# A change to a kernel

A Trainium2 kernel in raw Bass. Each change is traced through the code before it is run; then its result is given, and at the end why.

## The inputs

From the reference program:

~~~python
kernel_name = 'mk_conv_seq_d4_conv_nchw1024_r4_b827c9'
~~~

The reference program's inputs, by name, type and shape:

~~~text
x: float32 [1, 256, 32, 32]
L0_conv_mask: float32 [1, 4, 8, 8]
L0_conv_w1: float32 [64, 64, 1, 1]
L0_conv_w2: float32 [64, 16, 3, 3]
L0_conv_w3: float32 [256, 16, 1, 1]
L1_conv_w1: float32 [64, 256, 1, 1]
L1_conv_gn1_scale: float32 [64]
L1_conv_gn1_bias: float32 [64]
L1_conv_w_off: float32 [27, 64, 3, 3]
L1_conv_b_off: float32 [27]
L1_conv_w2: float32 [64, 64, 3, 3]
L1_conv_gn2_scale: float32 [64]
L1_conv_gn2_bias: float32 [64]
L1_conv_w3: float32 [256, 64, 1, 1]
L1_conv_gn3_scale: float32 [256]
L1_conv_gn3_bias: float32 [256]
L2_conv_w1: float32 [64, 256, 1, 1]
L2_conv_b1: float32 [64]
L2_conv_w_off: float32 [18, 64, 3, 3]
L2_conv_b_off: float32 [18]
L2_conv_w2: float32 [64, 64, 3, 3]
L2_conv_b2: float32 [64]
L2_conv_w3: float32 [256, 64, 1, 1]
L2_conv_b3: float32 [256]
L3_conv_theta_w: float32 [16, 256]
L3_conv_theta_b: float32 [16]
L3_conv_phi_w: float32 [16, 256]
L3_conv_phi_b: float32 [16]
L3_conv_g_w: float32 [16, 256]
L3_conv_g_b: float32 [16]
L3_conv_w_w: float32 [256, 16]
L3_conv_w_b: float32 [256]
L3_conv_bn_gamma: float32 [256]
L3_conv_bn_beta: float32 [256]
~~~

## The kernel

This version passes the check below.

~~~python
from contextlib import ExitStack
import concourse.bass as bass
from concourse import mybir
F32 = mybir.dt.float32
F32R = mybir.dt.float32r
I32 = mybir.dt.int32
ALU = mybir.AluOpType
ACT = mybir.ActivationFunctionType
P = 128
C = 256
CT = C // P
H = W = 32
N = H * W
HALF = N // 2
TILES = N // P
ROWS = P // W
HID = 64
TAPS = 9
TAPSETS = 6
DENSE = 2
GTAPS = TAPS - DENSE
PAIRS = GTAPS // 2
CHUNKS = DENSE * TILES
PARTS = [(0, 4), (4, GTAPS)]
UNITS = len(PARTS) * TILES
LAG = 3
BESIDE = [0, 0, 0, 1, 1, 1, 1, 2, 1, 2, 1, 1, 2, 1, 2, 0]
PREPARE = [(-1, -1, 0), (3, 4, 5)]
HRING = 3
SRING = 4
CORNERS = 4
PATCH = CORNERS * HID
PW = W + 2
GROUPS0 = 4
G0 = HID // GROUPS0
D = 16
EPS = 1e-5
MAGIC = 1.5 * 2.0 ** 23
SLOT = 32
RUN = N // P
RING = 5
TPAD = H
FIRST = [("w1c", CT * G0), ("w1m", CT * GROUPS0), ("mask", 64), ("w2c", TAPSETS * G0),
         ("w2m", GROUPS0), ("w3c", HID), ("w3m", GROUPS0), ("ident", P)]
SECOND = [("g2", P), ("g8", P), ("base", 3 * TILES * TAPS), ("dbase", 3 * CHUNKS), ("sel", 3 * DENSE),
          ("b1w1", CT * HID), ("b1off", TAPS * 27), ("b1boff", 27), ("b1w2", (PAIRS + 1) * HID), ("b1wd", DENSE * HID), ("b1w3", C),
          ("gn1s", 1), ("gn1b", 1), ("gn2s", 1), ("gn2b", 1), ("gn3s", CT), ("gn3b", CT),
          ("b2w1", CT * HID), ("b2off", TAPS * 18), ("b2boff", 18), ("b2w2", (PAIRS + 1) * HID), ("b2wd", DENSE * HID), ("b2w3", C),
          ("b2b1", 1), ("b2b2", 1), ("b2b3", CT),
          ("pgw", CT * 2 * D), ("pgb", 2 * D), ("thw", CT * D), ("thb", 1), ("www", C),
          ("bns", CT), ("bnb", CT)]
B_C1 = 0
B_OM = 2
B_ST = [4, 2]
B_W4 = 3
B_OFF = 4
B_V = 0
B_D = 5
D_BANKS = 3
B_C3 = 4
def width(fields):
    return sum(n for _, n in fields)
def conv_chain(nc, x_in, first_in, second_in, wb_in, grid_in, out):
    with ExitStack() as ctx:
        def sb(name, shape, dt=F32):
            return ctx.enter_context(nc.sbuf_tensor(name, shape, dt))
        def sem(name):
            return ctx.enter_context(nc.semaphore(name))
        x0 = sb("x0", [P, CT, N])
        x1 = sb("x1", [P, CT, N])
        x2 = sb("x2", [P, CT, N])
        x3 = x1
        yo = x0
        first = sb("first", [P, width(FIRST)])
        second = sb("second", [P, width(SECOND)])
        fld = {}
        for tile, fields in ((first, FIRST), (second, SECOND)):
            at = 0
            for name, n in fields:
                fld[name] = tile[:, at:at + n]
                at += n
        ident = fld["ident"]
        mask_x = sb("mask_x", [P, 8, W])
        mask = sb("mask", [P, N])
        w1bd = sb("w1bd", [P, CT, 2, GROUPS0, G0])
        w2bd = sb("w2bd", [P, TAPSETS, GROUPS0, G0])
        w3bd = sb("w3bd", [HID, GROUPS0, HID])
        pad = sb("pad", [P, PW, PW])
        feat = sb("feat", [HID, N + RUN])
        split = sb("split", [P, PW, PW], F32R)
        offw = [sb(f"offw{b}", [P, TAPS, 4, SLOT], F32R) for b in range(2)]
        om_sb = sb("om_sb", [2 * SLOT + 2, N])
        m0 = sb("m0", [P, N])
        hid = 3 * [sb("hid", [HID, N])]
        feat_t = sb("feat_t", [P, RUN + 1, HID])
        bias_pos = [sb(f"bias_pos{b}", [P, 3, TILES, TAPS]) for b in range(2)]
        pos = sb("pos", [P, 3, TILES * TAPS])
        low = sb("low", [P, 2, TILES * TAPS])
        row_y = sb("row_y", [P, TILES * TAPS])
        dist = sb("dist", [P, 2, TILES * TAPS])
        absd = sb("absd", [P, 2, 2, TILES * TAPS])
        hat = sb("hat", [P, 2, 2, TILES * TAPS])
        sig = sb("sig", [P, TILES * TAPS])
        hat_m = sb("hat_m", [P, 2, TILES * TAPS])
        idx = [sb(f"idx{b}", [P, TILES * TAPS], I32) for b in range(2)]
        G = sb("G", [P, RING, GTAPS, PATCH])
        GW = sb("GW", [P, CORNERS, GTAPS, HID])
        GA = sb("GA", [P, 2, 2, GTAPS, HID])
        dbias = [sb(f"dbias{b}", [P, 3, DENSE, TILES]) for b in range(2)]
        sel = sb("sel", [2 * SLOT + 2, DENSE, 3, P])
        V = sb("V", [P, TILES, DENSE, HID])
        near_x = sb("near_x", [P, N])
        hat_x = sb("hat_x", [P, DENSE, N])
        mod_x = m0
        pos_y = sb("pos_y", [P, DENSE, N])
        near_y = sb("near_y", [P, 2, N])
        hat_y_own = sb("hat_y", [P, 2, N])
        hat_y = [hat_y_own[:, 0], hat_y_own[:, 1],
                 pad[:].rearrange("p y x -> p (y x)")[:, 0:N]]
        S_own = sb("S", [P, SRING - 1, N])
        S = [S_own[:, n] for n in range(SRING - 1)] + [mask[:]]
        sT = sb("sT", [P, 2, PAIRS + 1, P])
        st = sb("st", [P, CT, 2, 6])
        mv = sb("mv", [P, CT, 2])
        gm = sb("gm", [P, CT, 2])
        var = sb("var", [P, CT])
        rstd = sb("rstd", [P, CT])
        sc = sb("sc", [P, CT])
        nb = sb("nb", [P, CT])
        zeros = sb("zeros", [TPAD, P])
        half_neg = sb("half_neg", [P, CT])
        pg = sb("pg", [P, TILES, 2 * D])
        th = sb("th", [2 * D, N])
        mt = sb("mt", [D, D])
        at_w = sb("at_w", [D + 1, C])
        ps = ctx.enter_context(nc.psum_tensor("ps", [P, 8, 512], F32))
        table = [nc.dram_tensor(f"table{b}", (TPAD + N, PATCH), F32, kind="Internal").ap()
                 for b in range(2)]
        s_first, s_second, s_wb = sem("s_first"), sem("s_second"), sem("s_wb")
        s_x = [sem(f"s_x{t}") for t in range(CT)]
        s_zero = sem("s_zero")
        s_const = sem("s_const")
        s_mask = sem("s_mask")
        s_wbd = sem("s_wbd")
        s_d = sem("s_d")
        s_c1 = [sem(f"s_c1_{b}") for b in range(3)]
        s_pad = [sem(f"s_pad{b}") for b in range(3)]
        s_hi = [sem(f"s_hi{b}") for b in range(3)]
        s_lo = [sem(f"s_lo{b}") for b in range(3)]
        s_bpos = sem("s_bpos")
        s_offw = sem("s_offw")
        s_omA = sem("s_omA")
        s_omc = sem("s_omc")
        s_c2 = [sem(f"s_c2_{b}") for b in range(3)]
        s_hid = [sem(f"s_hid{b}") for b in range(3)]
        s_c3 = [sem(f"s_c3_{b}") for b in range(3)]
        s_t = [sem(f"s_t{b}") for b in range(3)]
        s_xa = [sem(f"s_xa{b}") for b in range(3)]
        s_xd = [sem(f"s_xd{b}") for b in range(3)]
        s_mv = sem("s_mv")
        s_gm = sem("s_gm")
        s_var = sem("s_var")
        s_pow = sem("s_pow")
        s_sb = sem("s_sb")
        s_tr = sem("s_tr")
        s_om = sem("s_om")
        s_ftA, s_ftD = sem("s_ftA"), sem("s_ftD")
        s_tab = [sem(f"s_tab{b}") for b in range(2)]
        s_pos, s_idx, s_dist, s_abs = sem("s_pos"), sem("s_idx"), sem("s_dist"), sem("s_abs")
        s_hat, s_sig, s_w4 = sem("s_hat"), sem("s_sig"), sem("s_w4")
        s_gather = [[[sem(f"s_gather{b}_{t}_{part}") for part in range(len(PARTS))]
                     for t in range(TILES)] for b in range(2)]
        s_gw = sem("s_gw")
        s_ga = sem("s_ga")
        s_grid = sem("s_grid")
        s_sel = sem("s_sel")
        s_dbias = sem("s_dbias")
        s_V = sem("s_V")
        s_full = [sem(f"s_full{n}") for n in range(D_BANKS)]
        s_free = [sem(f"s_free{n}") for n in range(D_BANKS)]
        s_nx = sem("s_nx")
        s_hx = sem("s_hx")
        s_hxm = sem("s_hxm")
        s_ny = sem("s_ny")
        s_hy = sem("s_hy")
        s_S = sem("s_S")
        s_dense = sem("s_dense")
        s_st = sem("s_st")
        s_sT = sem("s_sT")
        s_pgm, s_pg = sem("s_pgm"), sem("s_pg")
        s_thm, s_th = sem("s_thm"), sem("s_th")
        s_mtm, s_mt, s_atm, s_at = sem("s_mtm"), sem("s_mt"), sem("s_atm"), sem("s_at")
        s_wy, s_fin, s_yo, s_out = sem("s_wy"), sem("s_fin"), sem("s_yo"), sem("s_out")
        block = ctx.enter_context(nc.Block())
        def half(ap, h):
            return ap[:, h * HALF:(h + 1) * HALF]
        def interior(h, upper):
            p0, r0 = (HID, 0) if upper else (0, 1)
            r0 += h * H // 2
            return pad[p0:p0 + HID, r0:r0 + H // 2, 1:1 + W]
        def half_rows(h):
            return slice(1 + h * H // 2, 1 + (h + 1) * H // 2)
        def as_rows(ap):
            return ap.rearrange("p (y x) -> p y x", x=W)
        def quarter(m, h):
            return ps[:, B_C3 + 2 * m + h, :]
        def chunks_at(u):
            return range(sum(BESIDE[:u]), sum(BESIDE[:u + 1]))
        def prepared_at(u, b):
            return [(i, axis) for i in range(DENSE) for axis in range(3 - b)
                    if PREPARE[i][axis] == u]
        QUARTERS = [(h, m) for h in range(2) for m in range(CT)]
        order = [(b, i, axis, h) for b in range(2) for i in range(DENSE)
                 for axis in range(3 - b) for h in range(2)]
        def turn(*which):
            return order.index(which) % D_BANKS, order.index(which) // D_BANKS
        def table_view(tab, row, side):
            return tab[row:row + N, side * P:(side + 1) * P].rearrange("(p j) e -> p j e", j=RUN)
        def table_source():
            ap = feat_t[:, 0:RUN, :]
            return bass.AP(ap.tensor, ap.offset, [list(ap.ap[0]), [HID, RUN], [1, 2 * HID]])
        @block.sync
        def _(sp):
            sp.dma_start(first[:], first_in).then_inc(s_first, 16)
            sp.dma_start(x0[:, 1, :], x_in[1]).then_inc(s_x[1], 16)
            sp.dma_start(second[:], second_in).then_inc(s_second, 16)
            sp.dma_start(at_w[D:D + 1, :], wb_in).then_inc(s_wb, 16)
            sp.dma_start(om_sb[2 * SLOT:, :], grid_in).then_inc(s_grid, 16)
            sp.wait_ge(s_zero, 1)
            for b in range(2):
                sp.dma_start(table[b][0:TPAD, 0:P], zeros[:]).then_inc(s_tab[b], 16)
                sp.dma_start(table[b][N:N + TPAD, P:PATCH], zeros[:]).then_inc(s_tab[b], 16)
            for b in range(2):
                sp.wait_ge(s_ftA, b + 1)
                sp.wait_ge(s_ftD, b + 1)
                sp.dma_start(table_view(table[b], TPAD, 0), table_source()).then_inc(s_tab[b], 16)
            for q, (h, m) in enumerate(QUARTERS):
                if q % 2 == 0:
                    sp.wait_ge(s_yo, q + 1)
                    sp.dma_start(half(out[m], h), half(yo[:, m, :], h)).then_inc(s_out, 16)
            sp.wait_ge(s_out, 16 * len(QUARTERS))
        @block.gpsimd
        def _(pool):
            pool.memset(zeros[:], 0.0).then_inc(s_zero, 1)
            pool.memset(pad[:], 0.0).then_inc(s_const, 1)
            pool.memset(split[:].bitcast(F32), 0.0).then_inc(s_const, 1)
            for b in range(2):
                pool.memset(offw[b][:].bitcast(F32), 0.0).then_inc(s_const, 1)
            pool.memset(feat[:, N:], 0.0).then_inc(s_const, 1)
            pool.memset(half_neg[:], -0.5).then_inc(s_const, 1)
            pool.memset(th[:], 1.0).then_inc(s_const, 1)
            pool.wait_ge(s_first, 16)
            m8 = fld["mask"].rearrange("p (y x) -> p y x", x=8)
            pool.tensor_copy(mask_x[:].rearrange("p y (x r) -> p (y x) r", r=4),
                             fld["mask"][:, :, None].to_broadcast([P, 64, 4])).then_inc(s_mask, 1)
            pool.wait_ge(s_mask, 1)
            pool.tensor_copy(mask[:].rearrange("p (y r x) -> p y r x", r=4, x=W),
                             mask_x[:, :, None, :].to_broadcast([P, 8, 4, W])).then_inc(s_mask, 1)
            def power(norm, p, m):
                pool.wait_ge(s_var, norm)
                pool.tensor_tensor(rstd[0:p, 0:m], var[0:p, 0:m], half_neg[0:p, 0:m],
                                   ALU.pow).then_inc(s_pow, 1)
            def gathers(b):
                pool.wait_ge(s_tab[b], 64)
                for t in range(TILES):
                    done = b * TILES + t
                    if t % (TILES // 2) == 0:
                        pool.wait_ge(s_idx, 2 * b + t // (TILES // 2) + 1)
                    if done >= RING:
                        pool.wait_ge(s_gw, len(PARTS) * (done - RING + 1))
                    for k in range(GTAPS):
                        n = t * TAPS + k
                        pool.indirect_dma_start(
                            out=G[:, done % RING, k, :], out_offset=None, in_=table[b],
                            in_offset=bass.IndirectOffsetOnAxis(ap=idx[b][:, n:n + 1], axis=0),
                        ).then_inc(s_gather[b][t][int(k >= PARTS[1][0])], 16)
            power(1, HID, 1)
            gathers(0)
            power(2, HID, 1)
            power(3, P, CT)
            gathers(1)
            power(4, P, CT)
        @block.vector
        def _(dve):
            steps = [0]
            def then(ins):
                steps[0] += 1
                ins.then_inc(s_d, 1)
                dve.wait_ge(s_d, steps[0])
            def channel_stats(norm, p, m):
                for i in range(m):
                    then(dve.bn_aggr(mv[0:p, i, :], st[0:p, i, :, :].rearrange("p a b -> p (a b)")))
                for i in range(m):
                    ins = dve.scalar_tensor_tensor(out=mv[0:p, i, 1:2], in0=mv[0:p, i, 0:1],
                                                   scalar=mv[0:p, i, 0:1], in1=mv[0:p, i, 1:2],
                                                   op0=ALU.mult, op1=ALU.add)
                    ins.then_inc(s_mv, 1) if i == m - 1 else then(ins)
            def scale_bias(norm, p, m, stats, gamma, beta):
                dve.wait_ge(s_pow, norm)
                then(dve.tensor_tensor(sc[0:p, 0:m], rstd[0:p, 0:m], gamma, ALU.mult))
                then(dve.tensor_tensor(nb[0:p, 0:m], stats, sc[0:p, 0:m], ALU.mult))
                dve.tensor_tensor(nb[0:p, 0:m], beta, nb[0:p, 0:m], ALU.subtract).then_inc(s_sb, 1)
                dve.wait_ge(s_sb, norm)
            def group_norm(norm, p, m, gamma, beta):
                dve.wait_ge(s_gm, norm)
                then(dve.tensor_copy(gm[0:p, 0:m, :],
                                     ps[0:p, B_OM, 0:2 * m].rearrange("p (m s) -> p m s", s=2)))
                then(dve.tensor_tensor(var[0:p, 0:m], gm[0:p, 0:m, 0], gm[0:p, 0:m, 0], ALU.mult))
                then(dve.tensor_tensor(var[0:p, 0:m], gm[0:p, 0:m, 1], var[0:p, 0:m], ALU.subtract))
                dve.tensor_scalar(var[0:p, 0:m], var[0:p, 0:m], EPS, None, ALU.add).then_inc(s_var, 1)
                scale_bias(norm, p, m, gm[0:p, 0:m, 0], gamma, beta)
            dve.wait_ge(s_first, 16)
            w1c = fld["w1c"].rearrange("p (t o) -> p t o", t=CT)
            w1m = fld["w1m"].rearrange("p (t g) -> p t g", t=CT)
            for twice in range(2):
                dve.tensor_tensor(w1bd[:, :, twice],
                                  w1c[:, :, None, :].to_broadcast([P, CT, GROUPS0, G0]),
                                  w1m[:, :, :, None].to_broadcast([P, CT, GROUPS0, G0]),
                                  ALU.mult).then_inc(s_wbd, 1)
            w2c = fld["w2c"].rearrange("p (t o) -> p t o", t=TAPSETS)
            dve.tensor_tensor(w2bd[:], w2c[:, :, None, :].to_broadcast([P, TAPSETS, GROUPS0, G0]),
                              fld["w2m"][:, None, :, None].to_broadcast([P, TAPSETS, GROUPS0, G0]),
                              ALU.mult).then_inc(s_wbd, 1)
            dve.tensor_tensor(w3bd[:], fld["w3c"][0:HID, None, :].to_broadcast([HID, GROUPS0, HID]),
                              fld["w3m"][0:HID, :, None].to_broadcast([HID, GROUPS0, HID]),
                              ALU.mult).then_inc(s_wbd, 1)
            dve.wait_ge(s_mask, 2)
            dve.wait_ge(s_const, 7)
            for h in range(2):
                dve.wait_ge(s_c1[0], h + 1)
                then(dve.tensor_tensor(half(m0, h), ps[:, B_C1 + h, :], half(mask, h), ALU.mult))
                for upper in range(2):
                    p0 = HID * upper
                    dve.scalar_tensor_tensor(out=interior(h, upper),
                                             in0=as_rows(half(m0[p0:p0 + HID], h)), scalar=0.0,
                                             in1=as_rows(half(mask[p0:p0 + HID], h)),
                                             op0=ALU.max, op1=ALU.mult).then_inc(s_pad[0], 1)
            dve.wait_ge(s_second, 16)
            base = fld["base"].rearrange("p (a t k) -> p a t k", a=3, k=TAPS)
            dve.tensor_copy(sel[:].rearrange("p d a q -> p (d a) q"),
                            fld["sel"][0:2 * SLOT + 2, :, None]
                            .to_broadcast([2 * SLOT + 2, 3 * DENSE, P])).then_inc(s_sel, 1)
            dbase = fld["dbase"].rearrange("p (a d t) -> p a d t", a=3, d=DENSE)
            for b in range(2):
                bo = fld[f"b{b + 1}boff"].rearrange("p (a k) -> p a k", k=TAPS)
                dve.tensor_tensor(dbias[b][:, 0:3 - b], dbase[:, 0:3 - b],
                                  bo[:, 0:3 - b, GTAPS:, None].to_broadcast([P, 3 - b, DENSE, TILES]),
                                  ALU.add).then_inc(s_dbias, 1)
                n = (3 - b) * TAPS
                for a in range(3 - b):
                    dve.tensor_tensor(bias_pos[b][:, a], base[:, a],
                                      bo[:, a, None, :].to_broadcast([P, TILES, TAPS]),
                                      ALU.add).then_inc(s_bpos, 1)
                w = fld[f"b{b + 1}off"].rearrange("p (t o) -> p t o", o=n)
                then(dve.tensor_copy(offw[b][:, :, 0, 0:n], w))
                dve.tensor_tensor(offw[b][:, :, 1, 0:n], w, offw[b][:, :, 0, 0:n].bitcast(F32),
                                  ALU.subtract).then_inc(s_offw, 1)
            for h in range(2):
                dve.wait_ge(s_c2[0], h + 1)
                dve.scalar_tensor_tensor(out=half(hid[0], h), in0=ps[0:HID, B_OM + h, :], scalar=0.0,
                                         in1=half(mask[0:HID], h), op0=ALU.max,
                                         op1=ALU.mult).then_inc(s_hid[0], 1)
            for q, (h, m) in enumerate(QUARTERS):
                if m:
                    dve.wait_ge(s_c3[0], q + 1)
                    dve.tensor_scalar(half(x1[:, m, :], h), quarter(m, h), 0.0, None,
                                      ALU.max).then_inc(s_xd[0], 1)
            def split_image(b):
                for h in range(2):
                    rows = slice(1 + h * H // 2, 1 + (h + 1) * H // 2)
                    src = as_rows(half(feat, h))
                    dve.wait_ge(s_pad[b], h + 1)
                    hi = split[0:HID, rows, 1:1 + W]
                    dve.tensor_copy(hi, src).then_inc(s_hi[b], 1)
                    dve.wait_ge(s_hi[b], h + 1)
                    dve.tensor_tensor(split[HID:P, rows, 1:1 + W], src, hi.bitcast(F32),
                                      ALU.subtract).then_inc(s_lo[b], 1)
            def sampling(b):
                axes = 3 - b
                dve.wait_ge(s_tr, b + 1)
                dve.tensor_copy(feat_t[:, RUN, :], ps[:, B_C1 + 1, 0:HID]).then_inc(s_ftD, 1)
                if b:
                    dve.wait_ge(s_w4, 1)
                if not b:
                    dve.wait_ge(s_bpos, 5)
                for h in range(2):
                    om = (ps[:, B_OM + h, 0:TILES * SLOT]
                          .rearrange("p (t s o) -> p t s o", s=2, o=SLOT))
                    tiles = slice(h * TILES // 2, (h + 1) * TILES // 2)
                    n = slice(h * TILES // 2 * TAPS, (h + 1) * TILES // 2 * TAPS)
                    dve.wait_ge(s_om, 2 * b + h + 1)
                    out_pos = pos[:, 0:axes, n].rearrange("p a (t k) -> p t a k", k=TAPS)
                    for part, other in enumerate((bias_pos[b][:, 0:axes, tiles]
                                                  .rearrange("p a t k -> p t a k"), out_pos)):
                        dve.tensor_tensor(
                            out_pos,
                            om[:, :, part, 0:axes * TAPS].rearrange("p t (a k) -> p t a k", k=TAPS),
                            other, ALU.add).then_inc(s_pos, 1)
                        dve.wait_ge(s_pos, 4 * b + 2 * h + part + 1)
                    then(dve.tensor_scalar(low[:, :, n], pos[:, 0:2, n], -0.5, 0.0, ALU.add, ALU.max))
                    then(dve.tensor_scalar(low[:, :, n], low[:, :, n], MAGIC, MAGIC + W - 2,
                                           ALU.add, ALU.min))
                    then(dve.tensor_scalar(row_y[:, n], low[:, 1, n], MAGIC - TPAD // W, float(W),
                                           ALU.subtract, ALU.mult))
                    dve.scalar_tensor_tensor(out=idx[b][:, n], in0=low[:, 0, n], scalar=MAGIC,
                                             in1=row_y[:, n], op0=ALU.subtract,
                                             op1=ALU.add).then_inc(s_idx, 1)
                dve.scalar_tensor_tensor(out=dist[:], in0=low[:], scalar=MAGIC, in1=pos[:, 0:2],
                                         op0=ALU.subtract, op1=ALU.subtract).then_inc(s_dist, 1)
                dve.wait_ge(s_hat, b + 1)
                hy = hat[:, :, 1, :]
                if b == 0:
                    dve.wait_ge(s_sig, 1)
                    then(dve.tensor_tensor(hat_m[:], hat[:, :, 1, :],
                                           sig[:, None, :].to_broadcast([P, 2, TILES * TAPS]), ALU.mult))
                    hy = hat_m[:]
                w4 = ps[:, B_W4, 0:TILES * TAPS * CORNERS].rearrange("p (n y x) -> p n y x", x=2, y=2)
                hx = hat[:, :, 0, :]
                dve.tensor_tensor(
                    w4, hx.rearrange("p r n -> p n r")[:, :, None, :].to_broadcast([P, TILES * TAPS, 2, 2]),
                    hy.rearrange("p r n -> p n r")[:, :, :, None].to_broadcast([P, TILES * TAPS, 2, 2]),
                    ALU.mult).then_inc(s_w4, 1)
                dve.wait_ge(s_w4, b + 1)
            def modulate(i):
                dve.wait_ge(s_hx, i + 1)
                for h in range(2):
                    n, count = turn(0, i, 2, h)
                    dve.wait_ge(s_free[n], count + 1)
                dve.tensor_tensor(hat_x[:, i], hat_x[:, i], mod_x[:], ALU.mult).then_inc(s_hxm, 1)
                dve.wait_ge(s_hxm, i + 1)
            def positions_y(b, u):
                for i, axis in prepared_at(u, b):
                    if axis == 1:
                        for h in range(2):
                            n, count = turn(b, i, 1, h)
                            dve.wait_ge(s_full[n], count + 1)
                            dve.tensor_copy(half(pos_y[:, i], h), ps[:, B_D + n, :]).then_inc(s_free[n], 1)
            def weigh(b):
                positions_y(b, -1)
                for h in range(2):
                    dve.wait_ge(s_V, 2 * b + h + 1)
                    dve.tensor_copy(half(V[:].rearrange("p t d e -> p (t d e)"), h),
                                    ps[:, B_V + h, :])
                for u in range(UNITS):
                    for c in chunks_at(u + 1):
                        cd = b * CHUNKS + c
                        if c % TILES == 0:
                            if b == 0:
                                modulate(c // TILES)
                            else:
                                dve.wait_ge(s_hx, DENSE + c // TILES + 1)
                        dve.wait_ge(s_hy, cd + 1)
                        if cd >= SRING:
                            dve.wait_ge(s_dense, cd - SRING + 1)
                        dve.tensor_tensor(S[cd % SRING], hat_y[cd % HRING], hat_x[:, c // TILES],
                                          ALU.mult).then_inc(s_S, 1)
                    t, part = divmod(u, len(PARTS))
                    k0, k1 = PARTS[part]
                    done = b * UNITS + u
                    w = ps[:, B_W4, (t * TAPS + k0) * CORNERS:(t * TAPS + k1) * CORNERS]
                    dve.wait_ge(s_gather[b][t][part], 16 * (k1 - k0))
                    if done >= 2:
                        dve.wait_ge(s_ga, done - 1)
                    dve.tensor_tensor(
                        GW[:, :, k0:k1].rearrange("p c k e -> p k c e"),
                        G[:, (b * TILES + t) % RING, k0:k1].rearrange("p k (c e) -> p k c e", e=HID),
                        w.rearrange("p (k c) -> p k c", c=CORNERS)[:, :, :, None]
                        .to_broadcast([P, k1 - k0, CORNERS, HID]), ALU.mult).then_inc(s_gw, 1)
                    dve.wait_ge(s_gw, done + 1)
                    if done >= 4:
                        dve.wait_ge(s_st, done - 3)
                    dve.tensor_tensor(GA[:, t % 2, :, k0:k1], GW[:, 0:2, k0:k1], GW[:, 2:4, k0:k1],
                                      ALU.add).then_inc(s_ga, 1)
                    positions_y(b, u)
            for h in range(2):
                dve.wait_ge(s_c1[1], h + 1)
                then(dve.bn_stats(st[0:HID, 0, h, :], ps[0:HID, B_C1 + h, :]))
            channel_stats(1, HID, 1)
            group_norm(1, HID, 1, fld["gn1s"][0:HID], fld["gn1b"][0:HID])
            split_image(1)
            sampling(0)
            weigh(0)
            for h in range(2):
                dve.wait_ge(s_c2[1], h + 1)
                then(dve.bn_stats(st[0:HID, 0, h, :], ps[0:HID, B_C1 + h, :]))
            channel_stats(2, HID, 1)
            group_norm(2, HID, 1, fld["gn2s"][0:HID], fld["gn2b"][0:HID])
            for q, (h, m) in enumerate(QUARTERS):
                dve.wait_ge(s_c3[1], q + 1)
                then(dve.bn_stats(st[:, m, h, :], quarter(m, h)))
            channel_stats(3, P, CT)
            group_norm(3, P, CT, fld["gn3s"], fld["gn3b"])
            for h, m in QUARTERS:
                dve.scalar_tensor_tensor(out=half(x2[:, m, :], h), in0=quarter(m, h),
                                         scalar=sc[:, m:m + 1], in1=half(x1[:, m, :], h),
                                         op0=ALU.mult, op1=ALU.add).then_inc(s_t[1], 1)
            split_image(2)
            sampling(1)
            weigh(1)
            for q, (h, m) in enumerate(QUARTERS):
                if m:
                    dve.wait_ge(s_c3[2], q + 1)
                    dve.tensor_scalar(half(x3[:, m, :], h), quarter(m, h), fld["b2b3"][:, m:m + 1], 0.0,
                                      ALU.add, ALU.max).then_inc(s_xd[2], 1)
            dve.wait_ge(s_pgm, 1)
            dve.tensor_tensor(pg[:], ps[:, B_OM, 0:TILES * 2 * D].rearrange("p (t e) -> p t e", e=2 * D),
                              fld["pgb"][:, None, :].to_broadcast([P, TILES, 2 * D]),
                              ALU.add).then_inc(s_pg, 1)
            dve.wait_ge(s_mtm, 1)
            dve.tensor_scalar(mt[:], ps[0:D, B_W4, 0:D], 1.0 / N, None, ALU.mult).then_inc(s_mt, 1)
            dve.wait_ge(s_atm, 1)
            dve.tensor_copy(at_w[0:D, :], ps[0:D, B_W4, 0:C]).then_inc(s_at, 1)
            for q, (h, m) in enumerate(QUARTERS):
                dve.wait_ge(s_wy, q + 1)
                then(dve.bn_stats(st[:, m, h, :], quarter(m, h)))
            for m in range(CT):
                then(dve.bn_aggr(mv[:, m, :], st[:, m, :, :].rearrange("p a b -> p (a b)")))
            dve.tensor_scalar(var[:], mv[:, :, 1], EPS, None, ALU.add).then_inc(s_var, 1)
            scale_bias(4, P, CT, mv[:, :, 0], fld["bns"], fld["bnb"])
            for q, (h, m) in enumerate(QUARTERS):
                dve.wait_ge(s_fin, q + 1)
                dve.tensor_tensor(half(yo[:, m, :], h), half(yo[:, m, :], h), half(x3[:, m, :], h),
                                  ALU.add).then_inc(s_yo, 1)
        @block.scalar
        def _(act):
            act.dma_start(x0[:, 0, :], x_in[0]).then_inc(s_x[0], 16)
            for q, (h, m) in enumerate(QUARTERS):
                if not m:
                    act.wait_ge(s_c3[0], q + 1)
                    act.activation(half(x1[:, m, :], h), quarter(m, h), ACT.Relu).then_inc(s_xa[0], 1)
            def features(b, scale, bias):
                for h in range(2):
                    act.activation(half(feat, h), ps[0:HID, B_C1 + h, :], ACT.Relu,
                                   scale=scale, bias=bias).then_inc(s_pad[b], 1)
            def sampling(b):
                act.wait_ge(s_tr, b + 1)
                act.activation(feat_t[:, 0:RUN, :], ps[:, B_C1, :].rearrange("p (j e) -> p j e", e=HID),
                               ACT.Copy).then_inc(s_ftA, 1)
                act.wait_ge(s_ftA, b + 1)
                act.wait_ge(s_ftD, b + 1)
                act.dma_start(table_view(table[b], 0, 1), table_source()).then_inc(s_tab[b], 16)
                for h in range(2):
                    act.wait_ge(s_omc, 2 * b + h + 1)
                    act.activation(half(om_sb[0:2 * SLOT], h), ps[0:2 * SLOT, B_OFF + h, :],
                                   ACT.Copy).then_inc(s_omA, 1)
                if b == 0:
                    act.wait_ge(s_pos, 4)
                    act.activation(sig[:], pos[:, 2], ACT.Sigmoid).then_inc(s_sig, 1)
                act.wait_ge(s_dist, b + 1)
                for r in range(2):
                    act.activation(absd[:, r], dist[:], ACT.Abs, bias=float(r)).then_inc(s_abs, 1)
                act.wait_ge(s_abs, 2 * b + 2)
                act.activation(hat[:], absd[:], ACT.Relu, scale=-1.0, bias=1.0).then_inc(s_hat, 1)
            def prepare_x(b, i):
                done = b * DENSE + i
                if b:
                    act.wait_ge(s_S, (i + 1) * TILES)
                if done:
                    act.wait_ge(s_hx, done)
                for h in range(2):
                    n, count = turn(b, i, 0, h)
                    act.wait_ge(s_full[n], count + 1)
                    act.activation(half(near_x, h), ps[:, B_D + n, :], ACT.Abs,
                                   bias=dbias[b][:, 0, i, 0:1]).then_inc(s_free[n], 1)
                for h in range(2):
                    n, count = turn(b, i, 0, h)
                    act.wait_ge(s_free[n], count + 1)
                act.activation(hat_x[:, i], near_x[:], ACT.Relu, scale=-1.0, bias=1.0).then_inc(s_hx, 1)
            def prepare_modulation(b, i):
                if i:
                    act.wait_ge(s_hxm, i)
                for h in range(2):
                    n, count = turn(b, i, 2, h)
                    act.wait_ge(s_full[n], count + 1)
                    act.activation(half(mod_x, h), ps[:, B_D + n, :], ACT.Sigmoid,
                                   bias=dbias[b][:, 2, i, 0:1]).then_inc(s_free[n], 1)
            def prepare(b, u):
                for i, axis in prepared_at(u, b):
                    if axis == 0:
                        prepare_x(b, i)
                    if axis == 2:
                        prepare_modulation(b, i)
            def chunk(b, c):
                cd = b * CHUNKS + c
                if c % TILES == 0:
                    for h in range(2):
                        n, count = turn(b, c // TILES, 1, h)
                        act.wait_ge(s_free[n], count + 1)
                if cd >= 2:
                    act.wait_ge(s_hy, cd - 1)
                if cd >= HRING:
                    act.wait_ge(s_S, cd - HRING + 1)
                act.activation(near_y[:, c % 2], pos_y[:, c // TILES], ACT.Abs,
                               bias=dbias[b][:, 1, c // TILES, c % TILES:c % TILES + 1]).then_inc(s_ny, 1)
                act.wait_ge(s_ny, cd + 1)
                act.activation(hat_y[cd % HRING], near_y[:, c % 2], ACT.Relu,
                               scale=-1.0, bias=1.0).then_inc(s_hy, 1)
            def samples(b):
                act.wait_ge(s_dbias, 2)
                prepare(b, -1)
                for u in range(UNITS):
                    for c in chunks_at(u + 3):
                        chunk(b, c)
                    t, part = divmod(u, len(PARTS))
                    act.wait_ge(s_st, b * UNITS + u + 1)
                    act.activation(sT[:, t % 2, 2 * part:2 * part + 2], ps[:, B_ST[part], 0:2 * P]
                                   .rearrange("p (q n) -> p q n", n=P), ACT.Copy).then_inc(s_sT, 1)
                    prepare(b, u)
            act.wait_ge(s_sb, 1)
            features(1, sc[0:HID, 0:1], nb[0:HID, 0:1])
            sampling(0)
            samples(0)
            act.wait_ge(s_sb, 2)
            for h in range(2):
                act.activation(half(hid[1], h), ps[0:HID, B_C1 + h, :], ACT.Relu,
                               scale=sc[0:HID, 0:1], bias=nb[0:HID, 0:1]).then_inc(s_hid[1], 1)
            for q, (h, m) in enumerate(QUARTERS):
                act.wait_ge(s_t[1], q + 1)
                act.activation(half(x2[:, m, :], h), half(x2[:, m, :], h), ACT.Relu,
                               bias=nb[:, m:m + 1]).then_inc(s_xd[1] if m else s_xa[1], 1)
            act.wait_ge(s_c1[2], 2)
            features(2, 1.0, fld["b2b1"][0:HID])
            sampling(1)
            samples(1)
            for h in range(2):
                act.wait_ge(s_c2[2], h + 1)
                act.activation(half(hid[2], h), ps[0:HID, B_C1 + h, :], ACT.Relu,
                               bias=fld["b2b2"][0:HID]).then_inc(s_hid[2], 1)
            for q, (h, m) in enumerate(QUARTERS):
                if not m:
                    act.wait_ge(s_c3[2], q + 1)
                    act.activation(half(x3[:, m, :], h), quarter(m, h), ACT.Relu,
                                   bias=fld["b2b3"][:, m:m + 1]).then_inc(s_xa[2], 1)
            for h in range(2):
                act.wait_ge(s_thm, h + 1)
                act.activation(half(th[0:D], h), ps[0:D, B_C1 + h, :], ACT.Identity,
                               bias=fld["thb"][0:D]).then_inc(s_th, 1)
            act.wait_ge(s_sb, 4)
            for q, (h, m) in enumerate(QUARTERS):
                act.activation(half(yo[:, m, :], h), quarter(m, h), ACT.Identity,
                               scale=sc[:, m:m + 1], bias=nb[:, m:m + 1]).then_inc(s_fin, 1)
                if q % 2:
                    act.wait_ge(s_yo, q + 1)
                    act.dma_start(half(out[m], h), half(yo[:, m, :], h)).then_inc(s_out, 16)
        @block.tensor
        def _(pe):
            def conv1(b, weights, src, ready=()):
                m = weights.shape[2]
                for h in range(2):
                    for halves in ready:
                        pe.wait_ge(halves, h + 1)
                    for t in range(CT):
                        mm = pe.matmul(ps[0:m, B_C1 + h, :], weights[:, t, :], half(src[:, t, :], h),
                                       start=(t == 0), stop=(t == CT - 1))
                    mm.then_inc(s_c1[b], 1)
            def tapsets():
                return [(P, 0, kx) for kx in range(3)] + [(HID, 2, kx) for kx in range(3)]
            def residual(src, quarters):
                for h, m in quarters:
                    pe.matmul(quarter(m, h), ident, half(src[:, m, :], h), start=True, stop=False)
            def conv3(b, weights, start):
                for h in range(2):
                    pe.wait_ge(s_hid[b], h + 1)
                    for m in range(CT):
                        pe.matmul(quarter(m, h), weights[:, m * P:(m + 1) * P], half(hid[b], h),
                                  start=start, stop=True).then_inc(s_c3[b], 1)
            def group_stats(norm, p, m, matrix):
                pe.wait_ge(s_mv, norm)
                pe.matmul(ps[0:p, B_OM, 0:2 * m], matrix[0:p, 0:p],
                          mv[0:p, 0:m, :].rearrange("p m s -> p (m s)"),
                          start=True, stop=True).then_inc(s_gm, 1)
            def features(b):
                pe.wait_ge(s_pad[b + 1], 2)
                for j in range(RUN + 1):
                    tr = pe.transpose(ps[:, B_C1 + j // RUN, (j % RUN) * HID:(j % RUN + 1) * HID],
                                      feat[:, j:j + (P - 1) * RUN + 1:RUN], ident[0:HID, 0:HID])
                tr.then_inc(s_tr, 1)
                pe.wait_ge(s_offw, b + 1)
                pe.wait_ge(s_lo[b + 1], 2)
                def to_pixels(h):
                    pe.wait_ge(s_omA, 2 * b + h + 1)
                    for t in range(TILES // 2):
                        om = pe.transpose(ps[:, B_OM + h, t * 2 * SLOT:(t + 1) * 2 * SLOT],
                                          half(om_sb[0:2 * SLOT], h)[:, t * P:(t + 1) * P],
                                          ident[0:2 * SLOT, 0:2 * SLOT])
                    om.then_inc(s_om, 1)
                for h in range(2):
                    for k in range(TAPS):
                        r = h * H // 2 + k // 3
                        om = pe.matmul(ps[:, B_OFF + h, :],
                                       offw[b][:, k].rearrange("p s o -> p (s o)"),
                                       split[:, r:r + H // 2, k % 3:k % 3 + W],
                                       start=(k == 0), stop=(k == TAPS - 1))
                        if h and k == 3:
                            to_pixels(0)
                    om.then_inc(s_omc, 1)
                to_pixels(1)
            def deform(b, weights, dense_weights):
                w = weights.rearrange("p (q o) -> p q o", o=HID)
                for h in range(2):
                    for t in range(4):
                        mm = pe.matmul(ps[:, B_V + h, t * P:(t + 1) * P],
                                       feat[:, (4 * h + t) * P:(4 * h + t + 1) * P],
                                       dense_weights[0:HID, :], start=True, stop=True)
                    mm.then_inc(s_V, 1)
                def positions(u):
                    for i, axis in prepared_at(u, b):
                        for h in range(2):
                            n, count = turn(b, i, axis, h)
                            if count:
                                pe.wait_ge(s_free[n], count)
                            pe.matmul(ps[:, B_D + n, :], sel[:, i, axis, :], half(om_sb, h),
                                      start=True, stop=True).then_inc(s_full[n], 1)
                def dense(c):
                    pe.wait_ge(s_S, b * CHUNKS + c + 1)
                    for h in range(2):
                        mm = pe.matmul(ps[0:HID, B_C1 + h, :], V[:, c % TILES, c // TILES, :],
                                       half(S[(b * CHUNKS + c) % SRING], h), start=(c == 0),
                                       stop=(c == CHUNKS - 1 and h == 0))
                    mm.then_inc(s_dense, 1)
                def pairs(u):
                    return range(u % 2 * 2, u % 2 * 2 + 2)
                def contract(u):
                    t = u // len(PARTS)
                    pe.wait_ge(s_sT, b * UNITS + u + 1)
                    for q in pairs(u):
                        mm = pe.matmul(ps[0:HID, B_C1 + t // 4, t % 4 * P:(t % 4 + 1) * P], w[:, q, :],
                                       sT[:, t % 2, q], start=False, stop=(u == UNITS - 1 and q == PAIRS))
                    if u == UNITS - 1:
                        mm.then_inc(s_c2[b + 1], 2)
                if b == 0:
                    pe.wait_ge(s_grid, 16)
                    pe.wait_ge(s_sel, 1)
                positions(-1)
                for u in range(UNITS):
                    for c in chunks_at(u):
                        dense(c)
                    if u == UNITS - 1 and b:
                        residual(x2, QUARTERS[1:])
                    t, part = divmod(u, len(PARTS))
                    done = b * UNITS + u
                    if u >= LAG:
                        contract(u - LAG)
                    if u == UNITS - 1:
                        for late in range(u - LAG + 1, u):
                            contract(late)
                        if b:
                            residual(x2, QUARTERS[:1])
                    pe.wait_ge(s_ga, done + 1)
                    if done >= 2:
                        pe.wait_ge(s_sT, done - 1)
                    for q in pairs(u):
                        k = min(2 * q, GTAPS - 2)
                        for c in range(2):
                            mm = pe.matmul(ps[:, B_ST[part], q % 2 * P:(q % 2 + 1) * P],
                                           GA[:, t % 2, c, k:k + 2, :].rearrange("p k e -> p (k e)"),
                                           ident, is_transpose=True, start=(c == 0), stop=(c == 1))
                    mm.then_inc(s_st, 1)
                    positions(u)
                contract(UNITS - 1)
            pe.wait_ge(s_wbd, 4)
            for t in range(CT):
                pe.wait_ge(s_x[t], 16)
            conv1(0, w1bd[:].rearrange("p t d g o -> p t (d g o)"), x0)
            residual(x0, QUARTERS)
            pe.wait_ge(s_pad[0], 4)
            for h in range(2):
                for e, (p, r, kx) in enumerate(tapsets()):
                    r0 = r + h * H // 2
                    mm = pe.matmul(ps[0:HID, B_OM + h, :], w2bd[0:p, e].rearrange("p g o -> p (g o)"),
                                   pad[0:p, r0:r0 + H // 2, kx:kx + W],
                                   start=(e == 0), stop=(e == TAPSETS - 1))
                mm.then_inc(s_c2[0], 1)
            conv3(0, w3bd[:].rearrange("p g o -> p (g o)"), False)
            pe.wait_ge(s_second, 16)
            conv1(1, fld["b1w1"].rearrange("p (t o) -> p t o", o=HID), x1, (s_xa[0], s_xd[0]))
            group_stats(1, HID, 1, fld["g2"])
            features(0)
            deform(0, fld["b1w2"], fld["b1wd"])
            group_stats(2, HID, 1, fld["g2"])
            conv3(1, fld["b1w3"][0:HID], True)
            group_stats(3, P, CT, fld["g8"])
            conv1(2, fld["b2w1"].rearrange("p (t o) -> p t o", o=HID), x2, (s_xa[1], s_xd[1]))
            features(1)
            deform(1, fld["b2w2"], fld["b2wd"])
            conv3(2, fld["b2w3"][0:HID], False)
            pgw = fld["pgw"].rearrange("p (t e) -> p t e", e=2 * D)
            thw = fld["thw"].rearrange("p (t e) -> p t e", e=D)
            for h in range(2):
                pe.wait_ge(s_xa[2], h + 1)
                pe.wait_ge(s_xd[2], h + 1)
                for t in range(h * TILES // 2, (h + 1) * TILES // 2):
                    for i in range(CT):
                        mm = pe.matmul(ps[:, B_OM, t * 2 * D:(t + 1) * 2 * D],
                                       x3[:, i, t * P:(t + 1) * P], pgw[:, i, :],
                                       start=(i == 0), stop=(i == CT - 1))
                if h:
                    mm.then_inc(s_pgm, 1)
                for i in range(CT):
                    mm = pe.matmul(ps[0:D, B_C1 + h, :], thw[:, i, :], half(x3[:, i, :], h),
                                   start=(i == 0), stop=(i == CT - 1))
                mm.then_inc(s_thm, 1)
            pe.wait_ge(s_pg, 1)
            for t in range(TILES):
                mm = pe.matmul(ps[0:D, B_W4, 0:D], pg[:, t, D:2 * D], pg[:, t, 0:D],
                               start=(t == 0), stop=(t == TILES - 1))
            mm.then_inc(s_mtm, 1)
            pe.wait_ge(s_mt, 1)
            pe.matmul(ps[0:D, B_W4, 0:C], mt[:], fld["www"][0:D], start=True, stop=True).then_inc(s_atm, 1)
            pe.wait_ge(s_at, 1)
            pe.wait_ge(s_wb, 16)
            pe.wait_ge(s_th, 2)
            for h, m in QUARTERS:
                pe.matmul(quarter(m, h), at_w[:, m * P:(m + 1) * P], half(th[0:D + 1], h),
                          start=True, stop=True).then_inc(s_wy, 1)
def constants():
    import numpy as np
    p = np.arange(P)
    w1m = np.zeros((P, CT, GROUPS0), np.float32)
    for t in range(CT):
        w1m[p, t, 2 * t + p // HID] = 1
    wm = np.zeros((P, GROUPS0), np.float32)
    wm[p, p % HID // G0] = 1
    k = np.arange(TAPS)
    base = np.zeros((P, 3, TILES, TAPS), np.float32)
    t = np.arange(TILES)[None, :, None]
    base[:, 0] = (p % W)[:, None, None] + k % 3 - 1 + 0 * t
    base[:, 1] = (p // W)[:, None, None] + ROWS * t + k // 3 - 1
    dbase = np.zeros((P, 3, DENSE, TILES), np.float32)
    dbase[:, 0] = (GTAPS + np.arange(DENSE))[None, :, None] % 3 - 1 - (p % W)[:, None, None]
    dbase[:, 1] = ((GTAPS + np.arange(DENSE))[None, :, None] // 3 - 1 - (p // W)[:, None, None]
                   - ROWS * np.arange(TILES)[None, None, :])
    sel = np.zeros((P, DENSE, 3), np.float32)
    for i in range(DENSE):
        for axis in range(3):
            sel[[axis * TAPS + GTAPS + i, SLOT + axis * TAPS + GTAPS + i], i, axis] = 1
            if axis < 2:
                sel[2 * SLOT + axis, i, axis] = 1
    return {"w1m": w1m, "w2m": wm, "w3m": wm, "ident": np.eye(P, dtype=np.float32),
            "g2": np.kron(np.eye(P // 2), np.full((2, 2), 1 / 2)).astype(np.float32),
            "g8": np.kron(np.eye(P // 8), np.full((8, 8), 1 / 8)).astype(np.float32),
            "base": base, "dbase": dbase, "sel": sel}
def pack(fields, parts):
    import numpy as np
    packed = np.zeros((P, width(fields)), np.float32)
    at = 0
    for name, n in fields:
        a = parts[name]
        a = a.reshape(a.shape[0], -1)
        packed[:a.shape[0], at:at + a.shape[1]] = a
        at += n
    return packed
def lay_out(i):
    import numpy as np
    def col(v):
        return v.reshape(-1, P).T
    def twice(v):
        return np.concatenate([v, v]).reshape(P, 1)
    def tapsets(w):
        top = w[:, :, 0, :].transpose(1, 2, 0)
        mid = w[:, :, 1, :].transpose(1, 2, 0)
        low = w[:, :, 2, :].transpose(1, 2, 0)
        return np.concatenate([np.concatenate([top, low], 1), np.concatenate([mid, np.zeros_like(low)], 1)], 0)
    def taps(w):
        return np.tile(w.reshape(w.shape[0], HID, TAPS).transpose(1, 2, 0), (2, 1, 1))
    def channels(w):
        return w.reshape(w.shape[0], CT, P).transpose(2, 1, 0)
    def dense(w):
        return w.reshape(HID, HID, TAPS)[:, :, GTAPS:].transpose(1, 2, 0)
    def pairs(w):
        w = w.reshape(HID, HID, TAPS).transpose(2, 1, 0)[:GTAPS]
        w = np.concatenate([w[:-1], np.zeros_like(w[:1]), w[-1:]], 0)
        return w.reshape(PAIRS + 1, P, HID).transpose(1, 0, 2)
    def rows(v):
        return np.broadcast_to(v.reshape(1, -1), (P, v.size))
    xy = [2 * k + 1 for k in range(TAPS)] + [2 * k for k in range(TAPS)]
    w1 = i["L0_conv_w1"].reshape(CT, 2, G0, HID).transpose(1, 3, 0, 2).reshape(P, CT * G0)
    m = i["L0_conv_mask"].reshape(GROUPS0, 64)
    w3 = i["L0_conv_w3"].reshape(GROUPS0, HID, G0).transpose(0, 2, 1).reshape(HID, HID)
    w2 = tapsets(i["L0_conv_w2"].reshape(GROUPS0, G0, G0, 3, 3).transpose(1, 0, 2, 3, 4)
                 .reshape(G0, HID, 3, 3))
    parts = dict(constants())
    parts.update({
        "w1c": w1, "mask": np.tile(np.repeat(m, G0, 0), (2, 1)), "w2c": w2, "w3c": w3,
        "b1w1": channels(i["L1_conv_w1"].reshape(HID, C)), "b1off": taps(i["L1_conv_w_off"]),
        "b1boff": rows(i["L1_conv_b_off"]), "b1w2": pairs(i["L1_conv_w2"]),
        "b1wd": dense(i["L1_conv_w2"]), "b2wd": dense(i["L2_conv_w2"]),
        "b1w3": i["L1_conv_w3"].reshape(C, HID).T,
        "gn1s": twice(i["L1_conv_gn1_scale"]), "gn1b": twice(i["L1_conv_gn1_bias"]),
        "gn2s": twice(i["L1_conv_gn2_scale"]), "gn2b": twice(i["L1_conv_gn2_bias"]),
        "gn3s": col(i["L1_conv_gn3_scale"]), "gn3b": col(i["L1_conv_gn3_bias"]),
        "b2w1": channels(i["L2_conv_w1"].reshape(HID, C)), "b2off": taps(i["L2_conv_w_off"][xy]),
        "b2boff": rows(i["L2_conv_b_off"][xy]), "b2w2": pairs(i["L2_conv_w2"]),
        "b2w3": i["L2_conv_w3"].reshape(C, HID).T,
        "b2b1": twice(i["L2_conv_b1"]), "b2b2": twice(i["L2_conv_b2"]), "b2b3": col(i["L2_conv_b3"]),
        "pgw": channels(np.concatenate([i["L3_conv_phi_w"], i["L3_conv_g_w"]])),
        "pgb": rows(np.concatenate([i["L3_conv_phi_b"], i["L3_conv_g_b"]])),
        "thw": channels(i["L3_conv_theta_w"]), "thb": i["L3_conv_theta_b"].reshape(D, 1),
        "www": i["L3_conv_w_w"].T, "bns": col(i["L3_conv_bn_gamma"]), "bnb": col(i["L3_conv_bn_beta"]),
    })
    return {"x": i["x"].reshape(CT, P, N), "first": pack(FIRST, parts), "second": pack(SECOND, parts),
            "w_b": i["L3_conv_w_b"].reshape(1, C),
            "grid": np.stack([np.arange(N) % W, np.arange(N) // W]).astype(np.float32)}
def kernel(**inputs):
    import numpy as np
    import concourse.bacc as bacc
    from concourse.bass_utils import run_bass_kernel_spmd as run
    arrays = {f"in_{k}": np.ascontiguousarray(v)
              for k, v in lay_out({k: np.asarray(v) for k, v in inputs.items()}).items()}
    nc = bacc.Bacc("TRN2", target_bir_lowering=False, num_devices=1)
    args = [nc.dram_tensor(k, a.shape, mybir.dt.from_np(a.dtype), kind="ExternalInput").ap()
            for k, a in arrays.items()]
    out = nc.dram_tensor("out", (CT, P, N), F32, kind="ExternalOutput").ap()
    conv_chain(nc, *args, out)
    r = run(nc, [arrays], core_ids=[0])
    return r.results[0]["out"].reshape(1, C, H, W)
~~~

## The check

Each version is built for the chip and then run in the instruction-level simulator with its race detector on. The run must end, and the outputs must be finite and agree with the reference within bounds. A version can fail by a data race, a semaphore race, a deadlock, NaN or inf, wrong values, a read of memory that it has not written, or a refusal by the build. The simulator fills memory that was never written with NaN and refuses most reads of bytes that still belong to an earlier tile. The race detector takes semaphore waits and drains, with what follows from them, as order. Queue order serves between TensorE's matmuls and transposes, except in the row-tile case below; on another engine it does not order a compute instruction's write after an earlier compute instruction's read, whatever the distance. It also counts as data races, when nothing orders them, two engines on one PSUM bank and 32-partition quadrant, reads included; two matmuls from different row tiles of one tiling mode into one bank and quadrant; and two Pool instructions in which different Q7 cores both read or both write the same 16 partitions, the cores being counted from each operand's start partition. A wait on an engine's compute instruction covers its earlier compute instructions. Most reads of SBUF or PSUM bytes last written under another tensor's name are refused, padding included.

## Change 1, to the kernel above

~~~diff
--- before.py
+++ after.py
@@ -23,9 +23,9 @@
 CHUNKS = DENSE * TILES
 PARTS = [(0, 4), (4, GTAPS)]
 UNITS = len(PARTS) * TILES
-LAG = 3
-BESIDE = [0, 0, 0, 1, 1, 1, 1, 2, 1, 2, 1, 1, 2, 1, 2, 0]
-PREPARE = [(-1, -1, 0), (3, 4, 5)]
+LAG = 2
+BESIDE = [0, 0, 1, 1, 1, 1, 1, 1, 1, 2, 1, 1, 2, 1, 2, 0]
+PREPARE = [(-1, -1, -1), (3, 4, 5)]
 HRING = 3
 SRING = 4
 CORNERS = 4
@@ -442,7 +442,7 @@
                     dve.tensor_copy(half(V[:].rearrange("p t d e -> p (t d e)"), h),
                                     ps[:, B_V + h, :])
                 for u in range(UNITS):
-                    for c in chunks_at(u + 1):
+                    for c in chunks_at(u):
                         cd = b * CHUNKS + c
                         if c % TILES == 0:
                             if b == 0:
@@ -599,7 +599,7 @@
                 act.wait_ge(s_dbias, 2)
                 prepare(b, -1)
                 for u in range(UNITS):
-                    for c in chunks_at(u + 3):
+                    for c in chunks_at(u + 2):
                         chunk(b, c)
                     t, part = divmod(u, len(PARTS))
                     act.wait_ge(s_st, b * UNITS + u + 1)
~~~

### Trace

1. The hunks, in order.
   - Constants: `LAG` 3→2 (distance from the transposes into banks 4/2 to `contract`). `BESIDE` is redistributed (units of `dense`, S and hat_y chunks). `PREPARE[0][2]` 0→-1 (modulation positions of i=0, banks 5..7, `s_full`, `s_free`, `mod_x`).
   - DVE `weigh`: `chunks_at(u + 1)`→`chunks_at(u)` (S ring, `s_hy`, `s_dense`, `s_S`).
   - ACT `samples`: `chunks_at(u + 3)`→`chunks_at(u + 2)` (hat_y ring, near_y).

2. Is every chunk issued? The new list sums to 7 (indices 2..8) +2+1+1+2+1+2 = 16 = CHUNKS. Units: c0 at 2, c1 at 3, c2 at 4, c3 at 5, c4 at 6, c5 at 7, c6 at 8, c7 and c8 at 9, c9 at 10, c10 at 11, c11 and c12 at 12, c13 at 13, c14 and c15 at 14. PE and DVE use the same unit. ACT starts at unit 2 of the schedule when u=0, and units 0 and 1 are empty, so none is skipped.

3. Does the bank rotation still follow `order`? For b=0, i=0 takes indices 0..5 at -1 and i=1 takes 6..11 at 3, 4, 5; PE issues them in that order. Index 3 (bank slot 0, count 1) needs `s_free[0]`≥1, from ACT's near_x h=0. Index 4 (slot 1) needs index 1, ACT's h=1. Index 5 (slot 2) needs index 2, freed by DVE in `positions_y(b, -1)`, which precedes its `s_V` waits. ACT runs `prepare_x(0,0)` and then `prepare_modulation(0,0)`. No cycle.
   Later, at u=4, index 9 needs `s_free[0]`≥3, from ACT's `prepare_x` at u=3. At u=5, index 11 needs `s_free[2]`≥3, from DVE's `positions_y` at 4. Each increment follows its `s_full`, whose matmul waited for the previous count, so thresholds are met by one increment only.

4. Is `mod_x` (m0) written too early? Its old DVE reads precede `s_pad[0]`, then PE, then the chain to ACT's `s_sb` wait. The second write at u=5 has `act.wait_ge(s_hxm, i)`; modulate(0) runs in DVE unit 2. modulate(1), before c8 at unit 9, needs ACT's unit 5 only.

5. PE `dense(c)` waits on S(c) in the same unit; can DVE supply it? S comes before GW(u) in DVE's unit. Its `s_dense` need is dense(c-4): S(4) in unit 6 needs dense(0) of unit 2; S(8) in unit 9 needs dense(4) of unit 6; S(12) in unit 12 needs dense(8) of unit 9; S(15) in unit 14 needs dense(11) of unit 12. All are earlier PE units. DVE's GA needs `s_st` of unit done-4 only.

6. ACT's chunk c waits for S(c-3) before it waits for `s_st` of u. Tight cases, for example: c8 at u=7 needs S(5), DVE unit 7; c12 at u=10 needs S(9), unit 10; c15 at u=12 needs S(12), unit 12. Those S sit at the start of DVE's unit, and their hat_y values were issued two ACT units before. Reaching that start needs st of earlier units only, so no cycle.

7. Does `contract(0)` now precede the bank clear? At PE unit 2, `dense(0)` comes first with start=True on banks 0 and 1, then contract(0) with start=False. The Trainium skill's PSUM page says such a start clears the has_written bits of the bank in its quadrants, so later adds are sound. The V copies out of banks 0/1 precede S(0) on DVE, and `s_S`≥1 covers them.

8. sT slots: ACT's unit u overwrites u-4's slot after `s_st`≥u+1; PE had issued contract(u-2) before those transposes. Closed, with more margin than before. For banks 4/2, `s_sT`≥done-1 still covers the last reader.

9. Tail: u=15 runs contract(13), then late range(14,15), i.e. contract(14), and finally contract(15). All 16 occur once. `residual(x2, QUARTERS[:1])` writes bank 4 after contract(14)'s `s_sT` wait for ACT's unit 14, its last reader. Banks 5..7 were drained by unit 4 in block 1. Bank 0's stop at c15 in unit 14 follows contract(7) at unit 9; bank 1 stops in contract(15).

10. Second block: `prepare_x(1,i)` waits for `s_S`≥8 or 16, all from block 0. cd=16 writes hat_y[1] after `s_S`≥14, covering S(13). The first chunk's `s_free` waits name indices 14 and 15, both prepared at -1. The S slot for cd=16 waits for dense(12).

11. No place gives a fault. The riskiest point is contract moving one unit earlier onto banks 0/1; it is closed by `dense(c)` at unit 2 standing ahead of `contract(u - LAG)`. The forecast is a pass.

Verdict before the run: it passes the check (chance of passing: 94 in 100).

### Result

The version passed the check.

## Why change 1 passed

A near version failed with a data race:

~~~text
RaceCondition: Single-core race (core 0)
WRITE(pos_y) without proper synchronization with prior op READ(pos_y) which is Activation instruction #17, but this WRITE is only synchronized with Activation instructions through #13.
Prior Instruction I-1047 : ACT Activation out=[dt.float32@near_y_set+1024:[[2048, 128], [1, 1024]]] in=[dt.float32@pos_y_set:[[2048, 128], [1, 1024]], dt.float32@dbias0_set+17:[[48, 128], [1, 1]], 1, 0] func=ActivationFunctionType.Abs  update:S[s_ny]++1
Current Instruction I-557 : DVE TensorCopy wait:S[s_full2]>=1 out=[dt.float32@pos_y_set:[[2048, 128], [1, 512]]] in=[dt.float32@ps_set+3584:[[4096, 128], [1, 512]]]  update:S[s_free2]++1
~~~

From that version to this one:

~~~diff
--- before.py
+++ after.py
@@ -24,7 +24,7 @@
 PARTS = [(0, 4), (4, GTAPS)]
 UNITS = len(PARTS) * TILES
-LAG = 3
+LAG = 2
 BESIDE = [0, 0, 1, 1, 1, 1, 1, 1, 1, 2, 1, 1, 2, 1, 2, 0]
-PREPARE = [(-1, -1, 0), (3, 4, 5)]
+PREPARE = [(-1, -1, -1), (3, 4, 5)]
 HRING = 3
 SRING = 4
@@ -443,5 +443,5 @@
                                     ps[:, B_V + h, :])
                 for u in range(UNITS):
-                    for c in chunks_at(u + 1):
+                    for c in chunks_at(u):
                         cd = b * CHUNKS + c
                         if c % TILES == 0:
@@ -600,5 +600,5 @@
                 prepare(b, -1)
                 for u in range(UNITS):
-                    for c in chunks_at(u + 3):
+                    for c in chunks_at(u + 2):
                         chunk(b, c)
                     t, part = divmod(u, len(PARTS))
~~~

The ACT lookahead is where this could most easily have broken. `samples` issues chunks from `chunks_at(u + 2)` beginning at u=0, so anything scheduled in an earlier unit is never issued. The new `BESIDE` first holds a chunk at unit 2, so `for c in chunks_at(u + 2):` still starts at c0.

The near version keeps this `BESIDE` but has `chunks_at(u + 3)`. ACT therefore starts at unit 3 with c1. Of c0 to c7 only the skipped c0 meets `if c % TILES == 0:`, which guards the `s_free` waits for the pos_y they read. The message fits: the ACT read uses `dbias0_set+17` (16 for axis 1, plus t=1) and writes `near_y_set+1024`, which is chunk 1 of block 0. The DVE write waits for `S[s_full2]>=1`, the first copy into pos_y. The read was not held behind that copy.

The kernel before the change had `u + 3` too, but its first chunk stood at unit 3. The near version would also likely stall at `act.wait_ge(s_ny, cd + 1)`, which for c1 wants 2 after one increment (not run). The deciding rule comes from the code: the lookahead must not exceed the first occupied unit.

On a chip. No chip run of this version is shown, and a pass in the simulator leaves that open.

The trace in hindsight. The forecast was right. Step 2 decided it: "ACT starts at unit 2 of the schedule when u=0, and units 0 and 1 are empty, so none is skipped". That is exactly what the near version breaks. Step 10 covers the `s_free` waits that cd=16 carries; step 3 covers the PE waits on the same semaphores and the increments that c0's waits count. Step 11 ranks the earlier contract as the riskiest point, whereas the near run broke at the skipped chunk, which step 2 had closed. The pass settles, for the simulator, the doubts about cycles in steps 5 and 6 and about bank reuse in steps 7 to 9.

To carry over. When a change moves work units in a schedule that engines read with different lookaheads, check for each engine that its first index does not pass the first occupied unit, above all where the first item alone carries a wait for those after it.
